# Vision transformer block: patch embedding, attention and routed expert feed-forward

A Trainium2 kernel in raw Bass, and a series of changes to it. Each change is traced through the code, then its result is given.

The kernel embeds 64 images as 2304 tokens in 18 tiles of 128, runs twelve-head attention, applies a common feed-forward to every tile, and then sends the tokens in 25 groups through experts chosen by a router. Each engine runs its own program: SP issues most loads and stores, the tensor engine does matmuls and transposes into PSUM banks, the scalar engine does copies, exponentials and GELU, and the vector and GPSIMD engines do the rest. The patch, mixer and group phases are software pipelines in which the engines handle different tiles at different lags within one step. Large buffers such as `ARENA` and `RINGS` are cut twice, so later phases reuse the bytes of earlier ones. All order between engines comes from counting semaphores, with thresholds mostly written in terms of the tile or group index.

## The inputs

The reference program's inputs, by name, type and shape:

~~~text
x: float32 [64, 3, 96, 96]
L0_tok_conv_w: float32 [192, 3, 16, 16]
L0_tok_conv_b: float32 [192]
L0_tok_pos_table: float32 [1024, 192]
L0_attn_Wq: float32 [192, 192]
L0_attn_Wk: float32 [192, 192]
L0_attn_bk: float32 [192]
L0_attn_Wv: float32 [192, 192]
L0_attn_bv: float32 [192]
L0_attn_gq: float32 [192]
L0_attn_gk: float32 [192]
L0_attn_Wo: float32 [192, 192]
L0_attn_bo: float32 [192]
L0_ffn_Ws: float32 [192, 9]
L0_ffn_bs: float32 [9]
L0_ffn_W1: float32 [9, 192, 768]
L0_ffn_b1: float32 [9, 768]
L0_ffn_W2: float32 [9, 768, 192]
L0_ffn_b2: float32 [9, 192]
~~~

## The kernel

This version passes the check below. Parts that the changes do not touch are left out, as marked.

~~~python
from contextlib import ExitStack
import concourse.bass as bass
from concourse import mybir
F32 = mybir.dt.float32
I32 = mybir.dt.int32
ALU = mybir.AluOpType
ACT = mybir.ActivationFunctionType
AX = mybir.AxisListType
P = 128
IMAGES, CHANNELS, SIDE = 64, 3, 96
PATCH = 16
GRID = SIDE // PATCH
SEQ = GRID * GRID
TOKENS = IMAGES * SEQ
TILES = TOKENS // P
D = 192
DB = D - P
PIXELS = CHANNELS * PATCH * PATCH
KC = PIXELS // P
HEADS, HD = 12, 16
HEADS_A = P // HD
TRIPLE = 3
TRIPLES = HEADS // TRIPLE
TW = TRIPLE * HD
OROWS = P - HD
CLEARED = 6
DFF = 768
FC = DFF // P
FH = DFF // 2
WCOLS = DFF + FH + FC
EXPERTS = 9
EPS = 1e-5
GROUPS = (TOKENS + (EXPERTS - 1) * (P - 1)) // P
AHEAD = 10
EARLY_ROWS = 4
ROW = D + 2
STEP_IMAGES = 2
ROW_PARTS = ((0, 2), (2, 8), (8, TILES))
STEPS = IMAGES // STEP_IMAGES
BASES_FIRST = 12
PAIR_STEPS = STEPS // 2
SPREAD_LAG, SCORE_LAG, WEIGH_LAG = 6, 7, 8
MIXER_START = TILES + 2
PATCH_END = WEIGH_LAG + PAIR_STEPS
STEP_TOKENS = STEP_IMAGES * SEQ
K3 = TRIPLE * SEQ
TE = TILES * EXPERTS
POS_TABLE_SIDE = 32
CONSTS = {}
# ... lines 50 to 55 left out
NCONST = _at
def tile_at(i, k):
    return 2 * i + k, k % 2, i + k // 2
def vit_kernel(nc, patches, conv_w, conv_b, pos, w_qkv, w_o, gq, gk, w_router, w1, w1_rest, w2, b2, consts, ids, out):
    packed = nc.dram_tensor("packed_tokens", (GROUPS * P, ROW), F32, kind="Internal").ap()
    v_dram = nc.dram_tensor("v_rows", (TOKENS, D), F32, kind="Internal").ap()
    v_by_image = v_dram.rearrange("(n k) d -> k n d", k=SEQ)
    with ExitStack() as ctx:
        def sb(name, cols, dt=F32):
            return ctx.enter_context(nc.sbuf_tensor(name, [P, cols], dt))
        def sem(name):
            return ctx.enter_context(nc.semaphore(name))
        bank = [ctx.enter_context(nc.psum_tensor(f"bank{i}", [P, 512], F32)) for i in range(4)]
        score_banks = [ctx.enter_context(nc.psum_tensor(f"score_banks{i}", [P, 2 * 512], F32)) for i in range(2)]
# ... lines 70 to 74 left out
        H = sb("H", TILES * D)
        QK = sb("QK", 4 * TOKENS)
        CST = sb("CST", NCONST)
        WO = sb("WO", 2 * D)
        WR = sb("WR", 2 * EXPERTS)
        NEGHALF = sb("NEGHALF", 2)
        LOG = sb("LOG", TE)
        KEEP1 = sb("KEEP1", TILES)
        SHARE = sb("SHARE", TILES)
        SLOT = sb("SLOT", TILES, I32)
        IDS = sb("IDS", TILES, I32)
        SLOT_ROWS = sb("SLOT_ROWS", 2 * GROUPS)
        ID = [sb(f"ID{i}", 1, I32) for i in range(2)]
        GROUP_EXPERT = sb("GROUP_EXPERT", GROUPS, I32)
        def const(name, rows=P):
            a, b = CONSTS[name]
            return CST[0:rows, a:b]
        ARENA = sb("ARENA", 5800)
        marks = [0]
        def cut(n):
            a = marks[0]
            marks[0] += n
            assert marks[0] <= 5800
            return ARENA[:, a:a + n]
        PT = [cut(KC * P) for _ in range(2)]
        CW = cut(KC * D)
        WQKV = [cut(3 * D) for _ in range(2)]
        XN = [cut(D) for _ in range(2)]
        QKN = [cut(4 * P) for _ in range(2)]
        VST = [cut(D) for _ in range(2)]
        marks[0] = 0
        HT = [cut(DFF) for _ in range(2)]
        XR = [cut(D) for _ in range(2)]
        at = marks[0]
        XF = [cut(ROW) for _ in range(2)]
        YR = [cut(D) for _ in range(2)]
        cut(EARLY_ROWS * ROW - 2 * (ROW + D))
        XN2_EARLY = ARENA[:, at:at + EARLY_ROWS * ROW]
        OR = [cut(2 * P) for _ in range(2)]
        BASE = [cut(D) for _ in range(4)]
        RT = cut(8 * TE)
        RINGS = sb("RINGS", 3600)
        def ring(at, n):
            return [RINGS[:, at + i * n:at + (i + 1) * n] for i in range(2)]
        nk, ns = 2 * STEP_IMAGES * K3, STEP_IMAGES * TRIPLES * SEQ
        KR = ring(0, nk)
        SB = ring(2 * nk, ns)
        PR = ring(2 * (nk + ns), ns)
        W1R = ring(0, WCOLS)
        XTF = ring(4 * DFF, 2 * P)
        XT = [sb(f"XT{i}", 2 * P) for i in range(2)]
        V2 = [sb(f"V2{i}", STEP_IMAGES * D) for i in range(2)]
        VS = [sb(f"VS{i}", STEP_IMAGES * TRIPLES * DB) for i in range(2)]
        NP2 = STEP_IMAGES * TRIPLES
        MX = sb("MX", NP2)
        SM = sb("SM", NP2)
        RC = sb("RC", NP2)
        R2 = [sb(f"R2{i}", TRIPLE * NP2) for i in range(2)]
        GAIN = sb("GAIN", 4)
        HM = sb("HM", TRIPLE)
        PM = sb("PM", TRIPLE)
        GM = sb("GM", 2 * TRIPLE)
        STH = sb("STH", 6)
        STQK = sb("STQK", 12)
        MVH = [sb(f"MVH{i}", 2) for i in range(2)]
        MVQK = [sb(f"MVQK{i}", 4) for i in range(2)]
        RSH = [sb(f"RSH{i}", 1) for i in range(2)]
        RSQK = [sb(f"RSQK{i}", 2) for i in range(2)]
        VE = sb("VE", 3)
        CB = sb("CB", D)
        SMALL = sb("SMALL", 16 * TILES)
        SMALLE = sb("SMALLE", 8 * EXPERTS)
        GCMP = sb("GCMP", GROUPS * EXPERTS)
        QA, QB = QK[:, 0:TOKENS], QK[:, TOKENS:2 * TOKENS]
        KA, KB = QK[:, 2 * TOKENS:3 * TOKENS], QK[:, 3 * TOKENS:4 * TOKENS]
        XN2T = QK[:, 2 * TOKENS:4 * TOKENS]
        XN2_LATE = RINGS[:, 0:(TILES - EARLY_ROWS) * ROW]
        assert 2 * P * TILES == 2 * TOKENS and (TILES - EARLY_ROWS) * ROW < 4 * DFF
        COMMON = QK[:, 0:2 * TOKENS].rearrange("p (g n) -> p g n", g=2)
        def xn2_rows(t):
            if t < EARLY_ROWS:
                return XN2_EARLY[:, t * ROW:(t + 1) * ROW]
            return XN2_LATE[:, (t - EARLY_ROWS) * ROW:(t - EARLY_ROWS + 1) * ROW]
        consts_in = sem("consts_in")
        pos_in = [sem(f"pos_in{i}") for i in range(3)]
        gains_in = sem("gains_in")
        conv_w_in = sem("conv_w_in")
        qkv_w_in = sem("qkv_w_in")
        mixer_w_in = sem("mixer_w_in")
        expert_w_in = sem("expert_w_in")
        patch_in = [sem(f"patch_in{i}") for i in range(2)]
        gains_ready = sem("gains_ready")
        set_up = sem("set_up")
        cleared = sem("cleared")
        masks = sem("masks")
        h_set = sem("h_set")
        conv_done = sem("conv_done")
        h_added = sem("h_added")
        h_stats = sem("h_stats")
        h_aggr = sem("h_aggr")
        h_rstd = sem("h_rstd")
        xn_ready = sem("xn_ready")
        h_plus_xn = sem("h_plus_xn")
        xt_transposed = sem("xt_transposed")
        xt_copied = sem("xt_copied")
        qk_done = sem("qk_done")
        v_done = sem("v_done")
        v_copied = sem("v_copied")
# ... lines 183 to 244 left out
        def ride(e):
            e.sem_inc(waited, 1)
        def stages(s, lags, counts):
            return [s - lag if 0 <= s - lag < count else None for lag, count in zip(lags, counts)]
        def two_by_two(e, step, lags, tiles, after=None, counts=None, start=0, outside=0):
            counts = counts or [tiles] * len(lags)
            last = max(lags)
            end = max(lag + count for lag, count in zip(lags, counts))
            first = max(last + 2, outside)
            first += (tiles - first) % 2
            assert start <= first < tiles <= min(lag + count for lag, count in zip(lags, counts))
            for s in range(start, first):
                step(0, stages(s, lags, counts))
            with e.Fori(0, (tiles - first) // 2) as i:
                for u in range(2):
                    step(i, [first + u - lag for lag in lags])
            for s in range(tiles, end):
                step(0, stages(s, lags, counts))
                if after:
                    after(s)
        def one_by_one(step, lags, tiles, after=None, counts=None, start=0):
            counts = counts or [tiles] * len(lags)
            for s in range(start, max(lag + count for lag, count in zip(lags, counts))):
                step(0, stages(s, lags, counts))
                if after and s >= tiles:
                    after(s)
        block = ctx.enter_context(nc.Block())
        @block.sync
        def _(sp):
            def h_rows(t0, t1):
                return slice(t0 * D, t1 * D)
            def load_rows(part):
                t0, t1 = ROW_PARTS[part]
                sp.dma_start(H[:, h_rows(t0, t1)], pos[:, h_rows(t0, t1)]).then_inc(pos_in[part], 16)
            sp.dma_start(PT[0], patches[0]).then_inc(patch_in[0], 16)
            sp.dma_start(CW, conv_w).then_inc(conv_w_in, 16)
            sp.dma_start(CB[:], conv_b).then_inc(pos_in[0], 16)
            load_rows(0)
            sp.dma_start(PT[1], patches[1]).then_inc(patch_in[1], 16)
            sp.dma_start(CST[:], consts).then_inc(consts_in, 16)
            for rows, n in ((slice(0, P), P), (slice(P, D + 1), DB + 1)):
                w = WQKV[rows.start // P][0:n]
                sp.dma_start(w[:, 0:D], w_qkv[rows, 0:D]).then_inc(qkv_w_in, 16)
                sp.dma_start(w[:, D:D + P], w_qkv[rows, D + DB:2 * D]).then_inc(qkv_w_in, 16)
                sp.dma_start(w[:, D + P:2 * D], w_qkv[rows, D:D + DB]).then_inc(qkv_w_in, 16)
                sp.dma_start(w[:, 2 * D:3 * D], w_qkv[rows, 2 * D:3 * D]).then_inc(qkv_w_in, 16)
            load_rows(1)
            def load_patch(t, par):
                sp.wait_ge(conv_done, t - 1)
                sp.dma_start(PT[par], patches[bass.ds(t, 1)].rearrange("a p n -> (a p) n")).then_inc(patch_in[par], 16)
            def store_v(t, par):
                sp.wait_ge(v_copied, t + 1)
                sp.dma_start(v_dram[bass.ds(t * P, P)], VST[par]).then_inc(v_stored[par], 16)
            def load_up(e):
                sp.dma_start(W1[:, bass.ds(e * WCOLS, DFF)], w1[:, bass.ds(e * DFF, DFF)]).then_inc(expert_w_in, 16)
                for g in range(2):
                    sp.dma_start(W1[g * DB:g * DB + DB, bass.ds(e * WCOLS + DFF, FH)],
                                 w1_rest[0:DB, bass.ds(e * DFF + g * FH, FH)]).then_inc(expert_w_in, 16)
            def load_down(e):
                cols = bass.ds(e * FC * D, FC * D)
                sp.dma_start(W2[:, cols], w2[:, cols]).then_inc(expert_w_in, 16)
            def v2_load(p, i, k):
                sp.wait_ge(v_stored[0], 16 * (i + (k + 2) // 2 + 1))
                sp.wait_ge(v_stored[1], 16 * (i + (k + 1) // 2 + 1))
                for par in range(2):
                    a = 2 * p + par
# ... lines 311 to 315 left out
            def load_step(i, ks):
                kp, kv, k2, ke = ks
                if kp == 4:
                    load_rows(2)
                    sp.wait_ge(cleared, CLEARED)
                    for j, g in enumerate((gq, gk)):
                        for t in range(TRIPLES):
                            b, c = t % 2, t // 2
                            sp.dma_start(GAIN[b * DB:b * DB + TW, 2 * j + c:2 * j + c + 1], g[t * TW:(t + 1) * TW]).then_inc(gains_in, 16)
                if kp == 7:
                    for dst, src in (*((WO[t % 2 * DB:t % 2 * DB + TW, t // 2 * D:t // 2 * D + D], w_o[t * TW:(t + 1) * TW]) for t in range(TRIPLES)),
                                     (WO[OROWS:OROWS + 1, D:2 * D], w_o[D:D + 1]), (WR[:, 0:EXPERTS], w_router[0:P]), (WR[0:DB + 1, EXPERTS:2 * EXPERTS], w_router[P:D + 1])):
                        sp.dma_start(dst, src).then_inc(mixer_w_in, 16)
                    sp.dma_start(IDS[:], ids).then_inc(mixer_w_in, 16)
                    sp.dma_start(B1[0:EXPERTS * FC, :], w1_rest[DB:DB + 1, :].rearrange("o (n p) -> (o n) p", p=P)).then_inc(b1_in, 16)
                if kp is not None and kp >= 2:
                    t, par, half = tile_at(i, kp)
                    load_patch(t, par)
# ... lines 334 to 344 left out
            def store_base(t):
                sp.wait_ge(base_ready, t + 1)
                sp.dma_start(out[t * P:t * P + P], BASE[t % 4]).then_inc(out_stored[t % 4], 16)
# ... lines 348 to 350 left out
            for r in range(2):
                sp.dma_start(XF[r], packed[r * P:r * P + P]).then_inc(xr_in[r], 16)
            sp.dma_start(SLOT_ROWS[:, :].rearrange("p (g w) -> p g w", w=2),
                         packed.rearrange("(g p) w -> p g w", p=P)[:, :, D:ROW]).then_inc(slot_rows_in, 16)
            for t in range(BASES_FIRST, TILES):
                store_base(t)
            def load_group(i, ks):
                n, par, half = tile_at(i, ks[0])
                sp.wait_ge(ffn_t_done, n - 1)
                sp.dma_start(XF[par], packed[bass.ds(n * P, P)]).then_inc(xr_in[par], 16)
            two_by_two(sp, load_group, (0,), GROUPS, start=2)
            for ring4 in range(4):
                sp.wait_ge(out_stored[ring4], 16 * len(range(ring4, TILES, 4)))
            for par in range(2):
                sp.wait_ge(y_added[par], 16 * len(range(par, GROUPS, 2)))
        @block.tensor
        def _(pe):
            ident = const("ident")
            def conv(i, k):
                t, par, half = tile_at(i, k)
                pe.wait_ge(patch_in[par], 16 * (half + 1))
                if k >= 1:
                    pe.wait_ge(h_added, t)
                for c in range(KC):
                    last = pe.matmul(bank[0][:, 0:D], PT[par][:, c * P:c * P + P], CW[:, c * D:c * D + D],
                                     start=c == 0, stop=c == KC - 1)
                last.then_inc(conv_done, 1)
            def transpose_tile(src, dst):
                pe.transpose(dst[:, 0:P], src[:, 0:P], ident)
                return pe.transpose(dst[0:DB, P:2 * P], src[:, P:D], ident)
            def transpose_xn(i, k):
                t, par, half = tile_at(i, k)
                pe.wait_ge(xn_ready, t + 1)
                if k == 0:
                    pe.wait_ge(consts_in, 16)
                if k >= 3:
                    pe.wait_ge(qkT_copied, t - 2)
                transpose_tile(XN[par], bank[1]).then_inc(xt_transposed, 1)
            weighed, projected = [0], [0]
            def project(i, k):
                t, par, half = tile_at(i, k)
                pe.wait_ge(xt_copied, t + 1)
                if k == 0:
                    pe.wait_ge(qkv_w_in, 128)
                    pe.wait_ge(set_up, 2)
                if k >= 1:
                    pe.wait_ge(qk_normed, t)
                x = XT[par]
                pe.matmul(bank[2][:, 0:2 * D], x[:, 0:P], WQKV[0][:, 0:2 * D], start=True, stop=False)
                pe.matmul(bank[2][:, 0:2 * D], x[0:DB + 1, P:2 * P], WQKV[1][0:DB + 1, 0:2 * D], start=False, stop=True).then_inc(qk_done, 1)
                if k >= 1:
                    pe.wait_ge(v_copied, t)
                if weighed[0]:
                    pe.wait_ge(o_copied, weighed[0])
                pe.matmul(bank[3][:, 0:D], x[:, 0:P], WQKV[0][:, 2 * D:3 * D], start=True, stop=False)
                pe.matmul(bank[3][:, 0:D], x[0:DB + 1, P:2 * P], WQKV[1][0:DB + 1, 2 * D:3 * D], start=False, stop=True).then_inc(v_done, 1)
                projected[0] = t + 1
            def transpose_qk(i, k):
                t, par, half = tile_at(i, k)
                pe.wait_ge(qk_normed, t + 1)
                pe.wait_ge(xt_copied, min(t + 3, TILES) if isinstance(t, int) else t + 3)
                for j in range(4):
                    last = pe.transpose(bank[1][:, j * P:j * P + P], QKN[par][:, j * P:j * P + P], ident)
                last.then_inc(qkT_done, 1)
            def scores(p, par, k):
# ... lines 416 to 419 left out
                for c in range(2):
                    for n in range(STEP_IMAGES):
                        m, to = c * STEP_IMAGES + n, (n * 2 + c) * SEQ
                        for b in range(2):
                            rows = slice(b * DB, b * DB + TW)
                            queries = QK[rows, c * TOKENS + a * STEP_TOKENS + n * SEQ:c * TOKENS + a * STEP_TOKENS + (n + 1) * SEQ]
                            last = pe.matmul(score_banks[par][0:K3, b * 512 + to:b * 512 + to + SEQ],
                                             KR[par][rows, m * K3:(m + 1) * K3], queries, start=True, stop=True)
                last.then_inc(scores_done, 1)
            def weigh_v(p, par):
                a = 2 * p + par
                pe.wait_ge(vs_ready, a + 1)
                pe.wait_ge(v_copied, projected[0])
                if a >= 1:
                    pe.wait_ge(o_copied, a)
                weighed[0] = a + 1
                for c in range(2):
                    for n in range(STEP_IMAGES):
                        for b in range(2):
                            at = (n * TRIPLES + 2 * c + b) * DB
                            m = b * 2 * STEP_IMAGES + n * 2 + c
                            col = D + c * STEP_TOKENS + n * SEQ
                            last = pe.matmul(bank[3][b * DB:b * DB + DB, col:col + SEQ], VS[par][0:K3, at:at + DB],
                                             PR[par][0:K3, m * SEQ:(m + 1) * SEQ], start=True, stop=True)
                last.then_inc(pv_done, 1)
            def patch_step(i, ks):
# ... lines 446 to 458 left out
                if kx is not None:
                    transpose_xn(i, kx)
                if k_weigh is not None and k_weigh != PAIR_STEPS - 1:
                    weigh_v(tile_at(i, k_weigh)[0], 1)
            def project_o(i, k):
# ... lines 464 to 471 left out
                o = OR[par]
                pe.matmul(bank[0][:, 0:D], o[0:OROWS, 0:P], WO[0:OROWS, 0:D], start=True, stop=False)
                pe.matmul(bank[0][:, 0:D], o[0:OROWS + 1, P:2 * P], WO[0:OROWS + 1, D:2 * D], start=False, stop=True).then_inc(w_done, 1)
            def ffn_up(n, x, w, guard):
                for c in range(FC):
                    g, at = c // (FC // 2), c % (FC // 2) * P
                    if guard and at == 0:
                        pe.wait_ge(gelu_done, 2 * n - 1 + g)
                    pe.matmul(bank[3 + g][:, at:at + P], w[:, c * P:c * P + P], x[:, 0:P],
                              start=at == 0, stop=False, skip_group_check=True)
                for c in range(FC // 2):
                    at = c * P
                    for g in range(2):
                        rows = slice(g * DB, g * DB + DB)
                        last = pe.matmul(bank[3 + g][:, at:at + P], w[rows, DFF + at:DFF + at + P], x[rows, P:2 * P],
                                         start=False, stop=True, skip_group_check=True)
                        if c == FC // 2 - 1:
                            last.then_inc(f1_done, 1)
# ... lines 490 to 498 left out
            def route(t, par, guard):
                if guard:
                    pe.wait_ge(log_copied, t)
                else:
                    pe.wait_ge(qk_normed, TILES)
                x = XT[par]
                pe.matmul(bank[2][:, 0:EXPERTS], x[:, 0:P], WR[:, 0:EXPERTS], start=True, stop=False)
                pe.matmul(bank[2][:, 0:EXPERTS], x[0:DB + 1, P:2 * P], WR[0:DB + 1, EXPERTS:2 * EXPERTS],
                          start=False, stop=True).then_inc(router_done, 1)
            def transpose_group(i, k):
                n, par, half = tile_at(i, k)
                pe.wait_ge(xr_in[par], 16 * (half + 1))
                if k >= 1:
                    pe.wait_ge(ffn_xt, n)
                transpose_tile(XF[par], bank[5]).then_inc(ffn_t_done, 1)
            def mixer_step(i, ks):
# ... lines 515 to 536 left out
                if k1 is not None:
                    t, par, half = tile_at(i, k1)
                    pe.wait_ge(xn2_ready, t + 1)
                    if k1 >= 1:
                        pe.wait_ge(xn2t_saved, t)
                    else:
                        pe.wait_ge(qkT_copied, TILES)
                    transpose_tile(XR[par], bank[1]).then_inc(xt1_done, 1)
            def count_ranks(s):
                if s == TILES + 1:
                    pe.wait_ge(chosen, 1)
                    onehot = RT[:, 0:TE]
                    pe.wait_ge(h2_added, TILES)
                    pe.matmul(bank[0][:, 0:TE], const("before"), onehot, start=True, stop=True)
                    pe.matmul(bank[2][:, 0:TE], const("ones"), onehot, start=True, stop=True).then_inc(ranks_done, 1)
            mixer_lags = (0, 1, 2, AHEAD, AHEAD + 1)
            def mixer_beside(s):
                if s == TILES:
                    pe.wait_ge(b1_in, 16)
                    pe.wait_ge(h_added, TILES)
                    pe.transpose(bank[0][:, 0:EXPERTS * FC], B1[0:EXPERTS * FC, :],
                                 ident[0:EXPERTS * FC, 0:EXPERTS * FC]).then_inc(b1_turned, 1)
                if s >= MIXER_START:
                    mixer_step(0, stages(s - MIXER_START, mixer_lags, [TILES] * 5))
                if s == PATCH_END - 1:
                    weigh_v(PAIR_STEPS - 1, 1)
            pe.sem_inc(qkT_done, 2)
            pe.wait_ge(conv_w_in, 16)
            one_by_one(patch_step, (0, 4, 2, 1, SCORE_LAG, WEIGH_LAG), TILES,
                       counts=(TILES,) * 4 + (PAIR_STEPS,) * 2, after=mixer_beside)
            one_by_one(mixer_step, mixer_lags, TILES, count_ranks, start=PATCH_END - MIXER_START)
            def group_step(i, ks):
                kt, kf, kh = ks
                if kt is not None and kt >= 2:
                    transpose_group(i, kt)
                if kf is not None:
                    n, par, half = tile_at(i, kf)
                    pe.wait_ge(w1_copied, n + 1)
                    pe.wait_ge(ffn_xt, n + 1)
                    ffn_up(TILES + n, XTF[par], W1R[par], True)
                if kh is not None:
                    n, par, half = tile_at(i, kh)
                    expert = pe.value_load(GROUP_EXPERT[0:1, bass.ds(n, 1)], min_val=0, max_val=EXPERTS - 1)
                    ffn_down(TILES + n, par, expert, True)
            pe.wait_ge(groups_ready, 1)
            two_by_two(pe, group_step, (0, 1, 2), GROUPS)
        @block.scalar
        def _(act):
            def copy_xt(dst, src):
                act.activation(dst[:, 0:P], src[:, 0:P], ACT.Copy)
                return act.activation(dst[0:DB, P:2 * P], src[0:DB, P:2 * P], ACT.Copy)
            def copy_twice(dst, src):
                act.activation(dst[:, 0:P], src[:, 0:P], ACT.Copy)
                act.activation(dst[0:DB, P:2 * P], src[0:DB, P:2 * P], ACT.Copy)
                return act.activation(dst[DB:P, P:2 * P], src[0:DB, P:2 * P], ACT.Copy)
            def exp_scores(p, par, k):
                a = 2 * p + par
                act.wait_ge(s_shifted, a + 1)
                if k >= 1:
                    act.wait_ge(pv_done, a - 1)
                act.activation(PR[par][0:K3, :], SB[par][0:K3, :], ACT.Exp, scale=HD ** -0.5).then_inc(exp_done, 1)
            def copy_o(p, par):
                a = 2 * p + par
                act.wait_ge(pv_done, a + 1)
                o = QK[0:OROWS, 0:2 * TOKENS].rearrange("p (c n) -> p c n", c=2)
                act.activation(o[:, :, bass.ds(a * STEP_TOKENS, STEP_TOKENS)],
                               bank[3][0:OROWS, D:D + 2 * STEP_TOKENS].rearrange("p (c n) -> p c n", c=2),
                               ACT.Copy).then_inc(o_copied, 1)
            def patch_step(i, ks):
# ... lines 606 to 626 left out
                if kx is not None:
# ... lines 628 to 631 left out
                    copy_xt(XT[par], bank[1]).then_inc(xt_copied, 1)
            def gelu(n, par, w, guard):
                for g in range(2):
                    act.wait_ge(f1_done, 2 * n + 1 + g)
                    if guard and g == 0:
                        act.wait_ge(y_done, n - 1)
                    for c in range(FC // 2):
                        to = g * FH + c * P
                        bias = DFF + FH + g * (FC // 2) + c
                        last = act.activation(HT[par][:, to:to + P], bank[3 + g][:, c * P:c * P + P], ACT.Gelu,
                                              bias=w[:, bias:bias + 1])
                    last.then_inc(gelu_done, 1)
            def mixer_step(i, ks):
                ko, kx, kg = ks
                if kg is not None:
                    t, par, half = tile_at(i, kg)
                    gelu(t, par, W1[:, 0:WCOLS], kg >= 2)
                if ko is not None:
                    t, par, half = tile_at(i, ko)
# ... lines 651 to 661 left out
                if kx is not None:
# ... lines 663 to 666 left out
                    if kx in (0, 2):
                        act.wait_ge(kr_ready, STEPS if kx else STEPS - 4)
                    copy_xt(XT[par], bank[1]).then_inc(xt1_copied, 1)
                    copy_twice(XN2T[:, bass.ds(t * 2 * P, 2 * P)], bank[1]).then_inc(xn2t_saved, 1)
            def exp_logits(s):
                if s == TILES + 2:
                    act.wait_ge(log_shifted, 1)
                    act.activation(RT[:, 3 * TE:4 * TE], RT[:, 2 * TE:3 * TE], ACT.Exp).then_inc(log_exp, 1)
            mixer_lags = (0, 2, AHEAD + 1)
            def mixer_beside(s):
                if s == TILES:
                    act.wait_ge(b1_turned, 1)
                    act.activation(W1[:, :].rearrange("p (e w) -> p e w", e=EXPERTS)[:, :, DFF + FH:WCOLS],
                                   bank[0][:, 0:EXPERTS * FC].rearrange("p (e c) -> p e c", e=EXPERTS),
                                   ACT.Copy).then_inc(b1_ready, 1)
                if s >= MIXER_START - 1:
                    mixer_step(0, stages(s - MIXER_START + 1, mixer_lags, [TILES] * 3))
            two_by_two(act, patch_step, (1, 2, 4, SCORE_LAG, WEIGH_LAG), TILES,
                       counts=(TILES,) * 3 + (PAIR_STEPS,) * 2, after=mixer_beside)
            two_by_two(act, mixer_step, mixer_lags, TILES, exp_logits, start=PATCH_END - MIXER_START + 1)
            def copy_group(n, par):
                act.wait_ge(ffn_t_done, n + 1)
                copy_twice(XTF[par], bank[5]).then_inc(ffn_xt, 1)
            def group_step(i, ks):
                kx, kg = ks
                if kx is not None and kx >= 2:
                    n, par, half = tile_at(i, kx)
                    act.wait_ge(f1_done, 2 * (TILES + n - 1))
                    copy_group(n, par)
                if kg is not None:
                    n, par, half = tile_at(i, kg)
                    gelu(TILES + n, par, W1R[par], True)
            for n in range(2):
                copy_group(n, n)
            two_by_two(act, group_step, (0, 1), GROUPS)
        @block.vector
        def _(dve):
            def norm(dst, src, mv, rstd):
                return dve.tensor_scalar(dst, src, mv[:, 0:1], rstd, ALU.subtract, ALU.mult)
            for par in range(2):
                dve.memset(XT[par][DB:DB + 1, P:2 * P], 1.0).then_inc(set_up, 1)
                dve.memset(QKN[par], 0.0).then_inc(cleared, 1)
                dve.memset(VS[par][:, :], 0.0).then_inc(cleared, 1)
            for t in (GAIN, WO):
                dve.memset(t[:, :], 0.0).then_inc(cleared, 1)
            dve.wait_ge(cleared, CLEARED)
            dve.wait_ge(h_set, 1)
            def attention_step(i, m, k_max, d, k_share):
                if k_share is not None:
                    p = tile_at(i, k_share)[0]
                    a = 2 * p + d
                    dve.wait_ge(exp_done, a + 1)
# ... lines 719 to 743 left out
            def patch_step(i, ks):
# ... lines 745 to 761 left out
                if kh == 4:
                    dve.wait_ge(consts_in, 16)
                    dve.wait_ge(gains_in, 128)
                    heads = const("heads_a")
                    dve.tensor_tensor(HM[:, :], heads[:, 0:TRIPLE], heads[:, DB // HD:DB // HD + TRIPLE], ALU.add).then_inc(masks, 1)
                    dve.tensor_copy(PM[0:K3, 0:2], const("parity", K3)).then_inc(masks, 1)
                    dve.reduce_sum(PM[0:K3, 2:3], const("parity", K3), axis=AX.X).then_inc(masks, 1)
# ... lines 769 to 839 left out
            def then(ins):
                steps[0] += 1
                ins.then_inc(rt, 1)
                dve.wait_ge(rt, steps[0])
            def te(n):
                return RT[:, n * TE:n * TE + TE]
            def by_tile(ap):
                return ap.rearrange("p (t e) -> p t e", e=EXPERTS)
            def by_expert(ap):
                return ap.rearrange("p (e t) -> p e t", t=TILES)
            def over_e(ap):
                return ap.unsqueeze(2).to_broadcast([P, TILES, EXPERTS])
            def over_t(ap):
                return ap.unsqueeze(1).to_broadcast([P, TILES, EXPERTS])
            def small(n):
                return SMALL[:, n * TILES:n * TILES + TILES]
            def per_e(n):
                return SMALLE[:, n * EXPERTS:n * EXPERTS + EXPERTS]
# ... lines 858 to 860 left out
            def choose():
                dve.wait_ge(log_copied, TILES)
                then(dve.reduce_max(top, by_tile(LOG[:, :]), axis=AX.X))
                dve.tensor_tensor(by_tile(shifted), by_tile(LOG[:, :]), over_e(top), ALU.subtract).then_inc(log_shifted, 1)
                then(dve.tensor_tensor(by_tile(scratch), by_tile(LOG[:, :]), over_e(top), ALU.is_equal))
                then(dve.tensor_tensor(by_tile(scratch), by_tile(scratch), over_t(const("first")), ALU.mult))
                then(dve.reduce_max(pick, by_tile(scratch), axis=AX.X))
                dve.tensor_tensor(by_tile(onehot), over_t(const("first")), over_e(pick), ALU.is_equal).then_inc(chosen, 1)
            def shares():
# ... lines 870 to 882 left out
                for place, t0, t1 in ((XN2_EARLY, 0, EARLY_ROWS), (XN2_LATE, EARLY_ROWS, TILES)):
                    rows = place.rearrange("p (t w) -> p t w", w=ROW)
                    dve.tensor_copy(rows[:, :, D], SHARE[:, t0:t1])
                    last = dve.tensor_copy(rows[:, :, D + 1].bitcast(I32), IDS[:, t0:t1])
                last.then_inc(rows_tagged, 1)
            def slots():
# ... lines 889 to 907 left out
            def group_experts():
                cmp = GCMP[0:1, :].rearrange("p (g e) -> p g e", e=EXPERTS)
                then(dve.tensor_tensor(cmp, per_e(1)[0:1, :].unsqueeze(1).to_broadcast([1, GROUPS, EXPERTS]),
                                       const("groups", 1).unsqueeze(2).to_broadcast([1, GROUPS, EXPERTS]), ALU.is_le))
                then(dve.reduce_sum(SMALL[0:1, 8 * TILES:8 * TILES + GROUPS], cmp, axis=AX.X))
                dve.tensor_scalar(GROUP_EXPERT[0:1, :], SMALL[0:1, 8 * TILES:8 * TILES + GROUPS], float(EXPERTS - 1), None,
                                  ALU.min).then_inc(groups_ready, 1)
            def copy_w1(n, par, guard):
                expert = dve.value_load(GROUP_EXPERT[0:1, bass.ds(n, 1)], min_val=0, max_val=EXPERTS - 1)
                if guard:
                    dve.wait_ge(gelu_done, 2 * (TILES + n - 1))
                dve.tensor_copy(W1R[par], W1[:, bass.ds(expert * WCOLS, WCOLS)]).then_inc(w1_copied, 1)
            def base(t):
                if t >= 4:
                    dve.wait_ge(out_stored[t % 4], 16 * (t // 4))
                dve.scalar_tensor_tensor(out=BASE[t % 4].rearrange("p (g n) -> p g n", g=2),
                                         in0=COMMON[:, :, t * (D // 2):(t + 1) * (D // 2)], scalar=KEEP1[:, t:t + 1],
                                         in1=H[:, t * D:t * D + D].rearrange("p (g n) -> p g n", g=2),
                                         op0=ALU.mult, op1=ALU.add).then_inc(base_ready, 1)
            def after_routing(s):
# ... lines 928 to 932 left out
                if s >= TILES + 4:
                    saved = s - AHEAD
                    dve.wait_ge(y_used, saved)
                    first = 4 * (s - TILES - 4) if s < TILES + 8 else saved - 1
                    for t in range(first, min(first + 4, saved)):
                        base(t)
            mixer_lags = (0, 2, AHEAD + 1)
            def mixer_beside(s):
                if s == MIXER_START - 1:
                    dve.wait_ge(v_done, TILES)
                    for par in range(2):
                        dve.memset(OR[par][P - 32:P, P:2 * P], 1.0).then_inc(set_up, 1)
                    dve.wait_ge(h_plus_xn, TILES)
                if s >= MIXER_START:
                    mixer_step(0, stages(s - MIXER_START, mixer_lags, [TILES] * 3))
# ... lines 948 to 951 left out
            def group_step(i, ks):
                kw, kh = ks
                if kw is not None:
                    n, par, half = tile_at(i, kw)
                    copy_w1(n, par, True)
                if kh is not None:
                    n, par, half = tile_at(i, kh)
                    expert = dve.value_load(GROUP_EXPERT[0:1, bass.ds(n, 1)], min_val=0, max_val=EXPERTS - 1)
                    dve.wait_ge(y_done, TILES + n + 1)
                    if kh >= 2:
                        dve.wait_ge(y_added[par], 16 * half)
                    dve.tensor_tensor(YR[par], bank[6 + par][:, 0:D], B2[:, bass.ds(expert * D, D)], ALU.add).then_inc(y_used, 1)
                    dve.wait_ge(y_used, TILES + n + 1)
                    if kh == 0:
                        dve.wait_ge(slot_rows_in, 16)
                    dve.tensor_scalar(YR[par], YR[par], SLOT_ROWS[:, bass.ds(n * 2, 1)], None, ALU.mult).then_inc(y_scaled, 1)
            two_by_two(dve, group_step, (0, 2), GROUPS, start=2)
        @block.gpsimd
        def _(pool):
            pool.memset(NEGHALF[:, :], -0.5).then_inc(zeroed, 1)
            def add_bias(t0, t1):
                h = H[:, t0 * D:t1 * D].rearrange("p (t d) -> p t d", d=D)
                pool.tensor_tensor(h, h, CB[:, :].unsqueeze(1).to_broadcast([P, t1 - t0, D]), ALU.add).then_inc(h_set, 1)
# ... lines 975 to 987 left out
            def share(p, par):
                a = 2 * p + par
                pool.wait_ge(denom, 3 * a + 3)
                pool.wait_ge(v2_in[par], 16 * TRIPLE * (p + 1))
                pool.tensor_tensor(VS[par][0:K3, :].rearrange("p (m w) -> p m w", w=DB)[:, :, 0:TW].rearrange("p m (h d) -> p m h d", d=HD),
                                   V2[par][0:K3, :].rearrange("p (m h d) -> p m h d", h=TRIPLE, d=HD),
                                   R2[par][0:K3, :].rearrange("p (m h) -> p m h", h=TRIPLE).unsqueeze(3).to_broadcast([K3, NP2, TRIPLE, HD]),
                                   ALU.mult).then_inc(vs_ready, 1)
            def tiles_of(p, par):
                return -(-(2 * p + par + 1) * STEP_TOKENS // P)
            in_loop = range(2, TILES - SPREAD_LAG)
            def k_tiles(p, par):
                if isinstance(p, int):
                    return tiles_of(p, par)
                return p + max(tiles_of(q, par) - q for q in in_loop)
            def patch_step(i, ks):
# ... lines 1004 to 1039 left out
                if k_share0 is not None:
                    share(tile_at(i, k_share0)[0], 0)
                if kh is not None and kh <= 7:
                    t = 2 * kh + 2
                    for part in (1, 2):
# ... lines 1045 to 1055 left out
            def mixer_step(i, ks):
                kh, = ks
                if kh is not None:
# ... lines 1059 to 1067 left out
                    if kh == EARLY_ROWS:
                        zero_packed()
                    rows = xn2_rows(t)[:, 0:D] if isinstance(t, int) else XN2_LATE[:, bass.ds((t - EARLY_ROWS) * ROW, D)]
                    pool.tensor_copy(rows, XR[par]).then_inc(xn2_saved, 1)
            mixer_lags = (0,)
            def mixer_beside(s):
                if s >= MIXER_START:
                    mixer_step(0, stages(s - MIXER_START, mixer_lags, [TILES]))
# ... lines 1076 to 1086 left out
            def group_step(i, ks):
                kh, = ks
                n, par, half = tile_at(i, kh)
                if kh >= 2:
                    pool.wait_ge(y_added[par], 16 * half)
                pool.tensor_copy(ID[par][:, :], SLOT_ROWS[:, bass.ds(2 * n + 1, 1)].bitcast(I32)).then_inc(id_ready, 1)
                pool.wait_ge(id_ready, n + 1)
                pool.wait_ge(y_scaled, n + 1)
                if kh >= 1:
                    pool.wait_ge(y_added[1 - par], 16 * (half + par))
                ride(pool)
                pool.indirect_dma_start(out, bass.IndirectOffsetOnAxis(ap=ID[par][:, 0:1], axis=0), YR[par], None,
                                        bounds_check=TOKENS - 1, oob_is_err=False,
                                        compute_op=ALU.add).then_inc(y_added[par], 16)
# ... lines 1101 to 1104 left out
def _consts(np):
    c = np.zeros((P, NCONST), np.float32)
    def put(name, value):
        a, b = CONSTS[name]
        c[:, a:b] = value
# ... lines 1110 to 1115 left out
    put("keep", np.tile(np.arange(TILES) > 0, EXPERTS))
# ... lines 1117 to 1121 left out
def _position_rows(np):
    edges = np.arange(1.0 / POS_TABLE_SIDE, 1.0, 1.0 / POS_TABLE_SIDE, dtype=np.float32)
    at = np.searchsorted(edges, np.arange(0.0, 1.0 - 1e-06, 1.0 / GRID, dtype=np.float32), side="right")
    return (at[:, None] * POS_TABLE_SIDE + at).reshape(-1)
def kernel(**inputs):
    import numpy as np
# ... lines 1128 to 1130 left out
    def with_row(w, b):
        return np.concatenate([w, b[None]], axis=0)
    x = g["x"].reshape(IMAGES, CHANNELS, GRID, PATCH, GRID, PATCH).transpose(1, 3, 5, 0, 2, 4)
    x = x.reshape(KC, P, TILES, P).transpose(2, 1, 0, 3).reshape(TILES, P, KC * P)
    zero = np.zeros((D,), np.float32)
    w_k = with_row(g["L0_attn_Wk"].T, g["L0_attn_bk"])
    w_qkv = np.concatenate([with_row(g["L0_attn_Wq"].T, zero), w_k[:, P:D], w_k[:, 0:P],
                            with_row(g["L0_attn_Wv"].T, g["L0_attn_bv"])], axis=1)
    pos = g["L0_tok_pos_table"][_position_rows(np)]
    pos = np.tile(pos, (IMAGES, 1)).reshape(TILES, P, D).transpose(1, 0, 2).reshape(P, TILES * D)
    w1 = g["L0_ffn_W1"].transpose(1, 0, 2).reshape(D, EXPERTS * DFF)
    arrays = {
        "patches": x,
        "conv_w": g["L0_tok_conv_w"].reshape(D, KC, P).transpose(2, 1, 0).reshape(P, KC * D),
        "conv_b": np.tile(g["L0_tok_conv_b"], (P, 1)),
        "pos": pos,
        "w_qkv": w_qkv,
        "w_o": with_row(g["L0_attn_Wo"].T, g["L0_attn_bo"]),
        "gq": g["L0_attn_gq"][:, None],
# ... lines 1150 to 1154 left out
        "b2": np.tile(g["L0_ffn_b2"].reshape(1, -1), (P, 1)),
# ... lines 1156 to 1160 left out
    args = [nc.dram_tensor(k, v.shape, mybir.dt.from_np(v.dtype), kind="ExternalInput").ap() for k, v in arrays.items()]
    out = nc.dram_tensor("out", (TOKENS, D), F32, kind="ExternalOutput").ap()
# ... lines 1163 to 1166 left out
~~~

## The check

Each version is built for the chip and then run in the instruction-level simulator with its race detector on. The run must end, and the outputs must be finite and agree with the reference within bounds. A version can fail by a data race (a PSUM bank conflict among them), a semaphore race, a deadlock, NaN or inf, wrong values, a read of memory that it has not written, or a refusal by the build. The simulator fills memory that was never written with NaN and refuses most reads of bytes that still belong to an earlier tile.

## Change 1, to the kernel above

~~~diff
--- before.py
+++ after.py
@@ -159,6 +159,8 @@
         pos_in = [sem(f"pos_in{i}") for i in range(3)]
         gains_in = sem("gains_in")
         conv_w_in = sem("conv_w_in")
+        first_in = sem("first_in")
+        first_w_in = sem("first_w_in")
         qkv_w_in = sem("qkv_w_in")
         mixer_w_in = sem("mixer_w_in")
         expert_w_in = sem("expert_w_in")
@@ -276,18 +278,15 @@
             def load_rows(part):
                 t0, t1 = ROW_PARTS[part]
                 sp.dma_start(H[:, h_rows(t0, t1)], pos[:, h_rows(t0, t1)]).then_inc(pos_in[part], 16)
-            sp.dma_start(PT[0], patches[0]).then_inc(patch_in[0], 16)
-            sp.dma_start(CW, conv_w).then_inc(conv_w_in, 16)
+            at = KC // 2
+            sp.dma_start(PT[0][:, 0:at * P], patches[0, :, 0:at * P]).then_inc(first_in, 16)
+            sp.dma_start(CW[:, 0:at * D], conv_w[:, 0:at * D]).then_inc(first_w_in, 16)
+            sp.dma_start(PT[0][:, at * P:KC * P], patches[0, :, at * P:KC * P]).then_inc(patch_in[0], 16)
+            sp.dma_start(CW[:, at * D:KC * D], conv_w[:, at * D:KC * D]).then_inc(conv_w_in, 16)
             sp.dma_start(CB[:], conv_b).then_inc(pos_in[0], 16)
             load_rows(0)
             sp.dma_start(PT[1], patches[1]).then_inc(patch_in[1], 16)
             sp.dma_start(CST[:], consts).then_inc(consts_in, 16)
-            for rows, n in ((slice(0, P), P), (slice(P, D + 1), DB + 1)):
-                w = WQKV[rows.start // P][0:n]
-                sp.dma_start(w[:, 0:D], w_qkv[rows, 0:D]).then_inc(qkv_w_in, 16)
-                sp.dma_start(w[:, D:D + P], w_qkv[rows, D + DB:2 * D]).then_inc(qkv_w_in, 16)
-                sp.dma_start(w[:, D + P:2 * D], w_qkv[rows, D:D + DB]).then_inc(qkv_w_in, 16)
-                sp.dma_start(w[:, 2 * D:3 * D], w_qkv[rows, 2 * D:3 * D]).then_inc(qkv_w_in, 16)
             load_rows(1)
             def load_patch(t, par):
                 sp.wait_ge(conv_done, t - 1)
@@ -368,10 +367,16 @@
             ident = const("ident")
             def conv(i, k):
                 t, par, half = tile_at(i, k)
-                pe.wait_ge(patch_in[par], 16 * (half + 1))
                 if k >= 1:
+                    pe.wait_ge(patch_in[par], 16 * (half + 1))
                     pe.wait_ge(h_added, t)
+                else:
+                    pe.wait_ge(first_in, 16)
+                    pe.wait_ge(conv_w_in, 16)
                 for c in range(KC):
+                    if k == 0 and c == KC // 2:
+                        pe.wait_ge(patch_in[0], 16)
+                        pe.wait_ge(conv_w_in, 16)
                     last = pe.matmul(bank[0][:, 0:D], PT[par][:, c * P:c * P + P], CW[:, c * D:c * D + D],
                                      start=c == 0, stop=c == KC - 1)
                 last.then_inc(conv_done, 1)
@@ -561,19 +566,18 @@
                 if s == PATCH_END - 1:
                     weigh_v(PAIR_STEPS - 1, 1)
             pe.sem_inc(qkT_done, 2)
-            pe.wait_ge(conv_w_in, 16)
             one_by_one(patch_step, (0, 4, 2, 1, SCORE_LAG, WEIGH_LAG), TILES,
                        counts=(TILES,) * 4 + (PAIR_STEPS,) * 2, after=mixer_beside)
             one_by_one(mixer_step, mixer_lags, TILES, count_ranks, start=PATCH_END - MIXER_START)
             def group_step(i, ks):
                 kt, kf, kh = ks
-                if kt is not None and kt >= 2:
-                    transpose_group(i, kt)
                 if kf is not None:
                     n, par, half = tile_at(i, kf)
                     pe.wait_ge(w1_copied, n + 1)
                     pe.wait_ge(ffn_xt, n + 1)
                     ffn_up(TILES + n, XTF[par], W1R[par], True)
+                if kt is not None and kt >= 2:
+                    transpose_group(i, kt)
                 if kh is not None:
                     n, par, half = tile_at(i, kh)
                     expert = pe.value_load(GROUP_EXPERT[0:1, bass.ds(n, 1)], min_val=0, max_val=EXPERTS - 1)
@@ -582,6 +586,12 @@
             two_by_two(pe, group_step, (0, 1, 2), GROUPS)
         @block.scalar
         def _(act):
+            for rows, n in ((slice(0, P), P), (slice(P, D + 1), DB + 1)):
+                w = WQKV[rows.start // P][0:n]
+                act.dma_start(w[:, 0:D], w_qkv[rows, 0:D]).then_inc(qkv_w_in, 16)
+                act.dma_start(w[:, D:D + P], w_qkv[rows, D + DB:2 * D]).then_inc(qkv_w_in, 16)
+                act.dma_start(w[:, D + P:2 * D], w_qkv[rows, D:D + DB]).then_inc(qkv_w_in, 16)
+                act.dma_start(w[:, 2 * D:3 * D], w_qkv[rows, 2 * D:3 * D]).then_inc(qkv_w_in, 16)
             def copy_xt(dst, src):
                 act.activation(dst[:, 0:P], src[:, 0:P], ACT.Copy)
                 return act.activation(dst[0:DB, P:2 * P], src[0:DB, P:2 * P], ACT.Copy)
@@ -689,13 +699,13 @@
                 copy_twice(XTF[par], bank[5]).then_inc(ffn_xt, 1)
             def group_step(i, ks):
                 kx, kg = ks
+                if kg is not None:
+                    n, par, half = tile_at(i, kg)
+                    gelu(TILES + n, par, W1R[par], True)
                 if kx is not None and kx >= 2:
                     n, par, half = tile_at(i, kx)
                     act.wait_ge(f1_done, 2 * (TILES + n - 1))
                     copy_group(n, par)
-                if kg is not None:
-                    n, par, half = tile_at(i, kg)
-                    gelu(TILES + n, par, W1R[par], True)
             for n in range(2):
                 copy_group(n, n)
             two_by_two(act, group_step, (0, 1), GROUPS)
~~~

The change splits the first tile's patch and conv_w loads into halves with new semaphores, issues the WQKV loads from the scalar engine, and reorders both group_step bodies. Two things are to be checked: whether the waits in conv put every matmul's read of CW after the DMA that fills those columns, and whether the new group_step orders leave each wait on ffn_xt, ffn_t_done and f1_done reachable.

`KC` is 6, so `at` is 3. SP's second DMA fills CW columns 0 to 575 and counts on `first_w_in`, which conv never names; its fourth fills columns 576 to 1151 and counts on `conv_w_in`. Tile 0 executes `pe.wait_ge(conv_w_in, 16)` before c = 0. Both DMAs have 128 partitions outermost, so each uses 16 SDMA engines. The Trainium skill's page "DMA: Bandwidth & Descriptors" says that a semaphore increment lands only after every earlier write from that SDMA engine. Sixteen increments on `conv_w_in` therefore cover both halves, and later tiles follow that wait on the tensor engine.

In step s, from 2 on, the tensor engine runs `ffn_up` for group s-1, then the transpose of group s; the scalar engine runs `gelu` for s-1, then `copy_group` for s. `ffn_up` needs `ffn_xt` at s and `gelu_done` at 2*(TILES+s-1), both from scalar step s-1 or earlier. It raises `f1_done` to 2*(TILES+s), enough for `gelu` and for the copy's 2*(TILES+s-1). The transpose needs the same `ffn_xt` and raises `ffn_t_done` to s+1, which the copy awaits. No circle forms.

Verdict: it passes the check.

Result: the version passed the check.

## Change 2, on top of change 1

~~~diff
--- before.py
+++ after.py
@@ -372,7 +372,7 @@
                     pe.wait_ge(h_added, t)
                 else:
                     pe.wait_ge(first_in, 16)
-                    pe.wait_ge(conv_w_in, 16)
+                    pe.wait_ge(first_w_in, 16)
                 for c in range(KC):
                     if k == 0 and c == KC // 2:
                         pe.wait_ge(patch_in[0], 16)
~~~

The change makes the first tile's conv wait on first_w_in instead of conv_w_in before its first matmul. Two things are to be checked: whether first_in and first_w_in together cover all columns of PT[0] and CW read for c below KC // 2, and whether the waits on patch_in[0] and conv_w_in at c == KC // 2 cover the remaining columns for this and later tiles.

For tile 0, `k` is 0, and the matmuls with c = 0, 1, 2 read PT[0] columns 0 to 383 and CW columns 0 to 575. With `at` equal to 3, the DMA of `PT[0][:, 0:at * P]` writes exactly those patch columns and adds 16 to `first_in`. The DMA of `CW[:, 0:at * D]` writes exactly those weight columns and adds 16 to `first_w_in`. Each semaphore has one DMA, so a wait for 16 is its full completion, and both waits stand before the loop over c.

At c = 3 the waits `pe.wait_ge(patch_in[0], 16)` and `pe.wait_ge(conv_w_in, 16)` come before the matmul. They count the DMAs of columns 384 to 767 of PT[0] and 576 to 1151 of CW, again one each, since `load_patch` for tile 2 first waits for `conv_done` at 1.

Tile 0 adds a single 16 to `patch_in[0]`, since its first half counts elsewhere. Tile 2 therefore asks for 32, which `load_patch` supplies, and tile 1 asks `patch_in[1]` for 16. CW is already complete for both, because they follow tile 0's waits in the tensor engine's program.

Verdict: it passes the check.

Result: the version passed the check.

## Change 3, to the kernel above

~~~diff
--- before.py
+++ after.py
@@ -561,7 +561,6 @@
                 if s == PATCH_END - 1:
                     weigh_v(PAIR_STEPS - 1, 1)
             pe.sem_inc(qkT_done, 2)
-            pe.wait_ge(conv_w_in, 16)
             one_by_one(patch_step, (0, 4, 2, 1, SCORE_LAG, WEIGH_LAG), TILES,
                        counts=(TILES,) * 4 + (PAIR_STEPS,) * 2, after=mixer_beside)
             one_by_one(mixer_step, mixer_lags, TILES, count_ranks, start=PATCH_END - MIXER_START)
~~~

The change removes the tensor engine's wait on conv_w_in ahead of the patch_step loop. Two things are to be checked: whether the waits that remain in conv order every matmul's read of CW after the DMA that writes it, and whether later writes to the ARENA bytes of CW, such as those of XR, are ordered after that DMA.

SP issues `sp.dma_start(PT[0], patches[0])` on `patch_in[0]`, and only then `sp.dma_start(CW, conv_w)` on `conv_w_in`. In conv, tile 0 waits for `patch_in[par]` at 16; the wait on `h_added` applies only from `k >= 1`. The Trainium skill's page "DMA: Bandwidth & Descriptors" says that an increment lands after every earlier write from its SDMA engine, which says nothing about a DMA queued later. So sixteen increments on `patch_in[0]` prove that the patches have landed and leave CW open. Tile 0's first matmul then reads `CW[:, c * D:c * D + D]` with c = 0 while that DMA may still be writing it.

HT takes two pieces of 768 columns, ARENA columns 0 to 1535, which is where the two PT buffers were. CW begins at column 1536, so HT does not touch it. XR, XF and YR do lie over CW, but they belong to the mixer and group phases.

The conflict therefore arises before any reuse: tile 0's first read of CW is unordered against the DMA that writes it, a data race.

Verdict: it fails with a data race.

Result: the version failed with a data race.

~~~text
RaceCondition: Single-core race (core 0)
READ(ARENA) without proper synchronization with prior op WRITE(ARENA) that updates conv_w_in to 16, but this READ only waited on conv_w_in >= 0. The prior op is SDMA packets on HWDGE queue of SP (qSPDynamicHW) engines 0,1,2,3,4,5,6,7,8,9,10,11,12,13,14,15 (#1 on engine 0).
Prior Instruction I-53 :  SP DMACopy out=[dt.float32@ARENA_set+1536:[[5800, 128], [1, 1152]]] in=[dt.float32@in_conv_w_set:[[1152, 128], [1, 1152]]] queue=qSPDynamicHW mode=Copy oob_is_err=True cce_op=AluOpType.bypass single_packet=False ant_dge_precooked=True  update:S[conv_w_in]+=16
[cut]
~~~
